# Adaptive-layernorm transformer block with causal attention and top-two mixture of experts

A Trainium2 kernel in raw Bass, and a series of changes to it. Each change is traced through the code, then its result is given.

Five engine programs run side by side and are ordered only by semaphores. In the first phase each program walks a list of numbered steps that pipelines eight batches: tables such as `AT` place each operation at a step, scores rotate through PSUM banks 0 to 2, and bank `M` serves most other products. Routing picks two experts per token, and each token is sent to `slots` as one row per picked expert that carries its gate and, in column `DEST`, the row of `picks` where its result belongs. In the second phase sixteen blocks of slots pass through the experts, `send` scatters the results into `picks`, and the vector engine adds both halves of `picks` to `xall`. The sync engine then stores `xall` to `out`.

## The inputs

The reference program's inputs, by name, type and shape:

~~~text
L0_attn_x: float32 [8, 512, 128]
L0_attn_Q: float32 [128, 16, 8]
L0_attn_K: float32 [128, 16, 8]
L0_attn_V: float32 [128, 16, 8]
L0_attn_O: float32 [128, 128]
L0_ffn_Wr: float32 [128, 8]
L0_ffn_br: float32 [8]
L0_ffn_W1: float32 [8, 128, 512]
L0_ffn_b1: float32 [8, 512]
L0_ffn_W2: float32 [8, 512, 128]
L0_ffn_b2: float32 [8, 128]
L0_c: float32 [8, 128]
L0_wmod: float32 [128, 768]
~~~

## The kernel

This version passes the check below. Parts that the changes do not touch are left out, as marked.

~~~python
from contextlib import ExitStack
import concourse.bass as bass
from concourse import mybir
F32 = mybir.dt.float32
BF16 = mybir.dt.bfloat16
U32 = mybir.dt.uint32
ALU = mybir.AluOpType
ACT = mybir.ActivationFunctionType
AX = mybir.AxisListType
P = 128
B, T, C, H = 8, 512, 128, 16
D = C // H
NT = T // P
N = B * T
E = 8
FF = 512
NF = FF // P
CAP = N * 2 // E
ROW = 2 * C + 2
MOD, H2, GATE, DEST = slice(0, C), slice(C, 2 * C), 2 * C, 2 * C + 1
FAR = 1.0e6
NEG = -3.0e38
EPS = 1e-5
SCALE = float(D) ** 0.5
HALVES = 2
HH = H // HALVES
ORDER = [0, 2, 4, 6, 1, 3, 5, 7]
PARTS = 3
QROWS = PARTS * D
SROWS = PARTS * QROWS
MROW = SROWS
LROWS = SROWS + PARTS
LOADS = 16 * 2 * PARTS
KPARTS = 2 * PARTS - 1
UNITS = ([(0, p, 1) for p in range(8)] + [(1, p, 1) for p in range(8)]
         + [(2, p, 2) for p in range(0, 8, 2)] + [(3, p, 4) for p in range(0, 8, 4)])
UH = len(UNITS)
UB = HALVES * UH
GROUPS = [range(0, 4), range(4, 8), range(8, 12), range(12, 16), range(16, 20), range(20, 22)]
GB = HALVES * len(GROUPS)
SRING = 3
TRING = 3
PRING = UH // 2
FILLS = 16
ZEROS = 8
FILL_AT = [UB + 42 + 6 * i for i in range(FILLS)] + [UB + 142 + 13 * i for i in range(ZEROS)]
def width(kind):
    return T - P * kind
def group_of(u):
    return [n for n, g in enumerate(GROUPS) if u in g][0]
def ring(s, n):
    return s % n if s < UB - UB % n else s - (UB - UB % n)
def ring_before(s, n):
    for back in range(1, UB):
        if ring((s - back) % UB, n) == ring(s, n):
            return (1, s - back + UB) if s < back else (0, s - back)
SCORE, SHIFT = UB, 88
OUT = SHIFT + UB
ROUTE = OUT + UB
LAST = ROUTE + 56
def due(n, g):
    b, s = divmod(n - g, UB)
    return b if s == 0 and 0 <= b < B else None
def unit(n, g):
    b, s = divmod(n - g, UB)
    return (b, s) if 0 <= b < B else (None, None)
PV_AT = [SHIFT + g for g in (8, 12, 13, 23, 23, 25, 27, 34, 34, 44, 45, 46)]
AT = {
    "stat1": 0, "mean1": 1, "dev1": 3, "norm1": 10, "h1_T": 15, "h1": 15, "q": 17, "q1": 18, "qr": 20, "q2": 21,
    "q3": 23, "k": 23, "k1": 22, "kr": 24, "k2": 27, "k3": 27, "v": 29, "v_copy": 29, "load0": 26, "load1": 48,
    "place": SCORE + 5, "n0": [SCORE + 23, SCORE + 25, SCORE + 25, SCORE + 26], "m0": SCORE + 35,
    "m0_copy": SCORE + 37, "mrow0": SCORE + 32, "n1": [SHIFT + 1, SHIFT + 2, SHIFT + 3, SHIFT + 4],
    "m1": SHIFT + 6, "m1_copy": SHIFT + 5, "mrow1": SHIFT + 7, "gate_wo": SHIFT + 24, "o0": SHIFT + 26,
    "o0_T": SHIFT + 31, "on0": [SHIFT + 33, SHIFT + 34, SHIFT + 34], "o1": OUT + 3, "o1_T": OUT + 8,
    "on1": [OUT + 7, OUT + 8, OUT + 8], "o_T": OUT + 13, "oT": OUT + 13, "proj": OUT + 25, "x1": OUT + 25,
    "gb": OUT + 10, "stat2": OUT + 26, "mean2": OUT + 26, "dev2": OUT + 28, "norm2": OUT + 35, "h2a": OUT + 44,
    "h2b": OUT + 45, "row_b": OUT + 40, "h2_T": OUT + 40, "h2": OUT + 39, "logit": OUT + 42, "gexp": ROUTE + 6,
    "rank": ROUTE + 11, "ids": ROUTE + 9, "qstore": 12, "kstore": 14,
}
R_LOG = 42
R_TOP1, R_LOG2, R_TOP2, R_GAP = (42, 42, 43, 43, 44), 45, (47, 47, 48, 48, 49), 50
R_SEL, R_SWAP, R_IDS, R_DEN, R_ONE, R_TWO, R_RANK = 51, 50, 54, 53, 54, 63, 54
SCATTER_AT = [ROUTE + g for g in (17, 21, 34, 34, 37, 47, 48, 52)]
M_USES = {
    "m1": ("m_copied", 2, 2), "o1_T": ("o_norm", 4, 4), "rank": ("r_carry", 1, 1), "o_T": ("oT_copied", 1, 1),
    "h1_T": ("h1_ready", 1, 1), "q": ("qr", 1, 1), "k": ("kr", 1, 1), "proj": ("x1_done", 1, 1),
    "v": ("v_copied", 1, 1), "o0_T": ("o_norm", 4, 2), "m0": ("m_copied", 2, 1), "h2_T": ("h2T_copied", 1, 1),
    "logit": ("r_log", 1, 1),
}
EARLY = 29
CLEAR, ROWS_OUT, MODULATE, REST = 47, 84, 26, 50
AHEAD = ("stat1", "mean1", "dev1", "norm1", "h1_T", "h1", "q", "q1", "qr", "q2", "q3", "k", "k1", "kr", "k2", "k3",
         "qstore", "kstore", "load0")
FIRST = {"v": 28, "v_copy": 28, "load1": AT["load0"] + 1}
def place(name, b):
    if b == 0 and name in FIRST:
        return FIRST[name]
    return AT[name] + UB * b - (EARLY if b == 1 and name in AHEAD else 0)
def at(n, name):
    for b in range(B):
        if place(name, b) == n:
            return b
    return None
# ... lines 104 to 110 left out
def adaln_moe_kernel(nc, x, wq, wk, wv, wo, wr, br, w1, b1, w2, b2, cT, wmod, out):
    ctx = ExitStack()
    with ctx:
        def sb(name, shape, dt=F32):
            return ctx.enter_context(nc.sbuf_tensor(name, shape, dt))
        def sem(name):
            return ctx.enter_context(nc.semaphore(name))
        modd = nc.dram_tensor("mod_dram", [B, 4 * C], F32).ap()
        qd = nc.dram_tensor("q_dram", [2, PARTS, P, T], BF16).ap()
        kd = nc.dram_tensor("k_dram", [2, KPARTS, P, T], BF16).ap()
        slots = nc.dram_tensor("slots_dram", [E * CAP, ROW], F32).ap()
        picks = nc.dram_tensor("picks_dram", [2 * N, C], F32).ap()
# ... lines 123 to 217 left out
        ps = ctx.enter_context(nc.psum_tensor("ps", [P, 8, T], F32))
        SB_, TB, OB, M = 0, SRING, SRING + TRING, SRING + TRING + 1
        mb = ps[:, M, :].bitcast(BF16)
        names = """maskrow_set x0_in x1_in x_in wqkv_in wo_in mod_w_in route_w_in b_in prefilled zeroed mod_stored modB_in
        c_exp c_set modT_mm modrow_mm mod_T mod_row mod_sgn mod_abs mod_max mod_out
        consts ident0 consts_b carry0 ones_set ones_in vpad_set
        s1_bn s1_var s1_v s1_rstd s1_norm s1_tr h1_ready
        q_mm k_mm v_mm v_copied q1 q2 q3 qr k1 k2 k3 kr v_placed
        q_stored k_stored half0_loaded0 half0_loaded1 half1_loaded0 half1_loaded1
        scored maxed n1 nr n2 n3 m_tr m_copied mrow0_in mrow1_in
        shifted expd masked pved o_copied o_tr o_rec o_norm oT_tr oT_copied proj_mm wo_ga x1_done
        s2_bn s2_var s2_v s2_rstd s2_norm h2_a h2_b rows_b h2T_tr h2T_copied logit_mm
        r_log r_top1 r_eq1 r_pick1 r_best1 r_swap r_hot1 r_log2 r_top2 r_eq2 r_pick2 r_best2 r_hot2 r_sel
        g_gap g_exp g_den g_one g_two id_set rank_mm r_rank r_carry r_prod r_myrank r_myslot
        r_over r_index scattered0 scattered1 sent_most id_next table_in
        w_in0 w_in1 slot_in0 slot_in1 slot_in2 slot_in3 slot_tr slot_T hid_mm hid_done y_mm y_add y_done dest_done
        picked0 picked1 gb_in0 gb_in1 x2_low x2 out_done""".split()
        S = {n: sem(n) for n in names}
        two_in = [sem(f"two_in{b}") for b in range(B)]
        low_in = [sem(f"low_in{b}") for b in range(0, B, 4)]
        block = ctx.enter_context(nc.Block())
        def earlier(b, back=1):
            return b >= back
        def down_bank(n, j):
            return (5, 6, 7, 4)[j] if n == 2 * E - 1 else 4 + n % 2
        @block.sync
        def _(sp):
            sp.dma_start(xall[:, 0], x[0].rearrange("(j p) c -> p j c", p=P)).then_inc(S["x0_in"], 16)
            sp.dma_start(wq_sb[:, :], wq).then_inc(S["wqkv_in"], 16)
            sp.dma_start(wk_sb[:, :], wk).then_inc(S["wqkv_in"], 16)
            sp.dma_start(wv_sb[:, :], wv).then_inc(S["wqkv_in"], 16)
            sp.dma_start(xall[:, 1], x[1].rearrange("(j p) c -> p j c", p=P)).then_inc(S["x1_in"], 16)
            sp.wait_ge(S["ones_set"], 1)
            for z in range(2):
                sp.dma_start(krows[MROW:LROWS, z].rearrange("p h (n m) -> p (h n) m", m=P),
                             onesb[0:PARTS, None, :].to_broadcast([PARTS, H * NT, P])).then_inc(S["ones_in"], 16)
            def load_rest():
                sp.dma_start(xall[:, 2:B], x[2:B].rearrange("b (j p) c -> p b j c", p=P)).then_inc(S["x_in"], 16)
                sp.dma_start(wo_sb[:, :], wo).then_inc(S["wo_in"], 16)
                sp.dma_start(wr_sb[:, :], wr).then_inc(S["route_w_in"], 16)
# ... lines 258 to 260 left out
            def store_modulation():
                sp.wait_ge(S["mod_out"], 3)
                sp.dma_start(modd, mrow).then_inc(S["mod_stored"], 16)
            def load_modulation():
                sp.wait_ge(S["mod_stored"], 16)
                sp.dma_start(modB[:, :, :], modd.partition_broadcast(P)).then_inc(S["modB_in"], 16)
# ... lines 267 to 294 left out
            def load_maxima(b, half):
                par, heads = b % 2, slice(half * HH, (half + 1) * HH)
                sp.wait_ge(S["m_copied"], 2 * b + half + 1)
                for i in range(PARTS):
                    sp.dma_start(qrows[MROW + i:MROW + i + 1, par, heads],
                                 mT[i * HH:(i + 1) * HH, half]).then_inc(S[f"mrow{half}_in"], 16)
# ... lines 301 to 308 left out
            def copy_row(b):
                sp.wait_ge(S["h2_b"], b + 1)
                if earlier(b, 2):
                    sp.wait_ge(S[f"scattered{b % 2}"], 16 * 2 * NT * (b // 2))
                sp.dma_start(rows[:, b % 2, 1, :, H2], rows[:, b % 2, 0, :, H2]).then_inc(S["rows_b"], 16)
# ... lines 314 to 350 left out
            def load_slots(n):
                if n >= 4:
                    sp.wait_ge(S["y_done"], NT * (n - 3))
                    sp.wait_ge(S["dest_done"], n - 3)
                sp.dma_start(slotin[:, n % 4], slots[n * T:(n + 1) * T, :].rearrange("(j p) c -> p j c", p=P))\
                  .then_inc(S[f"slot_in{n % 4}"], 16)
            def load_expert(e):
                if e >= 2:
                    sp.wait_ge(S["y_mm"], 2 * e - 2)
                sp.dma_start(w1_sb[:, e % 2], w1[e]).then_inc(S[f"w_in{e % 2}"], 16)
                sp.dma_start(w2_sb[:, e % 2], w2[e].rearrange("(k p) c -> p k c", p=P)).then_inc(S[f"w_in{e % 2}"], 16)
            sp.wait_ge(S["o_copied"], 2 * B)
            load_expert(0)
            load_expert(1)
            for par in range(2):
                sp.wait_ge(S[f"scattered{par}"], 16 * 2 * NT * (B // 2))
            for n in range(2 * E):
                load_slots(n)
                if n >= 4 and n % 2 == 0:
                    load_expert(n // 2)
            pv = picks.rearrange("(k b p j) c -> b k p j c", k=2, b=B, p=P)
            for k, e in ((0, E - 1), (1, E)):
                for par in range(2):
                    sp.wait_ge(S[f"picked{par}"], 16 * NT * e)
                for b in range(B):
                    sp.dma_start(two[:, b, k], pv[b, k]).then_inc(two_in[b] if k else low_in[b // 4], 16)
            for b in range(B):
                sp.wait_ge(S["x2"], b + 1)
                sp.dma_start(out[b].rearrange("(j p) c -> p j c", p=P), xall[:, b]).then_inc(S["out_done"], 16)
            sp.wait_ge(S["out_done"], 16 * B)
        @block.tensor
        def _(pe):
            mm = nc.tensor.matmul
            def idle_products(n, bank):
                for _ in range(n):
                    mm(ps[:, bank, :], onesb[:, :], onesb[:, None, :].to_broadcast([P, T // P, P]), start=True, stop=True)
            pe.wait_ge(S["ones_set"], 1)
            idle_products(10, SB_)
            pe.wait_ge(S["mod_w_in"], 32)
            pe.wait_ge(S["c_set"], 3)
            for j, z in enumerate((0, 1, 3, 4)):
                last = mm(ps[:, M, j * B:(j + 1) * B], wmod_sb[:, z * C:(z + 1) * C], csilu[:, :],
                          start=True, stop=True)
            last.then_inc(S["modT_mm"], 1)
            idle_products(7, SB_)
            pe.wait_ge(S["mod_T"], 4)
            pe.wait_ge(S["consts"], 7)
            pe.wait_ge(S["wqkv_in"], 48)
            def modulation_rows():
                mm(ps[0:B, OB, :], csilu[:, :], wmod_sb[:, 2 * C:6 * C], start=True, stop=True)\
                    .then_inc(S["modrow_mm"], 1)
            def m_free(name, b):
                use = m_before(name, b)
                if use:
                    pe.wait_ge(S[use[0]], use[1])
            def h1_T(b):
                pe.wait_ge(S["s1_norm"], NT * (b + 1))
                m_free("h1_T", b)
                for j in range(NT):
                    last = nc.tensor.transpose(ps[:, M, j * P:(j + 1) * P], l1[:, j, :], ident[:, :])
                last.then_inc(S["s1_tr"], 1)
            def queries(b):
                pe.wait_ge(S["h1_ready"], b + 1)
                m_free("q", b)
                mm(ps[:, M, :], wq_sb[:, :], h1T[:, :], start=True, stop=True).then_inc(S["q_mm"], 1)
            def keys(b):
                m_free("k", b)
                mm(ps[:, M, :], wk_sb[:, :], h1T[:, :], start=True, stop=True).then_inc(S["k_mm"], 1)
            def value_rows(b):
                m_free("v", b)
                for j in range(NT):
                    last = mm(ps[:, M, j * P:(j + 1) * P], h1T[:, j * P:(j + 1) * P], wv_sb[:, :],
                              start=True, stop=True)
                last.then_inc(S["v_mm"], 1)
# ... lines 425 to 431 left out
            def score(b, s):
                half, (kind, pos, nh) = s // UH, UNITS[s % UH]
                qb = NT - 1 - kind
                w = width(kind)
                if s % UH == 0:
                    pe.wait_ge(S[f"half{half}_loaded{b % 2}"], LOADS * (b // 2 + 1))
                back, before = ring_before(s, SRING)
                if not back or earlier(b):
                    pe.wait_ge(S["maxed"], UB * (b - back) + before + 1)
                bank = ps[:, SB_ + ring(s, SRING), :]
                for i in range(nh):
                    h = half * HH + pos + i
                    last = mm(bank[:, i * w:(i + 1) * w], qrows[0:SROWS, b % 2, h, qb * P:(qb + 1) * P],
                              krows[0:SROWS, b % 2, h, 0:w], start=(i == 0), stop=(nh == 1), skip_group_check=True)
                if nh == 1:
                    last.then_inc(S["scored"], 1)
                    return
                diag = bank[:, 0:nh * w].rearrange("p (n w) -> p n w", n=nh)[:, :, qb * P:w]
                mm(diag, identb[:, :], mask[:, 0:nh, :], start=False, stop=True,
                   skip_group_check=True).then_inc(S["scored"], 1)
# ... lines 452 to 487 left out
            def sums_T(b, half):
                pe.wait_ge(S["o_copied"], 2 * b + half + 1)
                m_free(f"o{half}_T", b)
                for j in range(NT):
                    last = nc.tensor.transpose(ps[:, M, j * P:(j + 1) * P], oS[:, half, j * P:(j + 1) * P],
                                               ident[:, :])
                last.then_inc(S["o_tr"], 1)
            def heads_T(b):
                pe.wait_ge(S["o_norm"], 4 * b + 4)
                m_free("o_T", b)
                for j in range(NT):
                    last = nc.tensor.transpose(ps[:, M, j * P:(j + 1) * P], on[:, j, :], ident[:, :])
                last.then_inc(S["oT_tr"], 1)
            def project(b):
# ... lines 502 to 507 left out
                last.then_inc(S["proj_mm"], 1)
            def h2_T(b):
                pe.wait_ge(S["s2_norm"], NT * (b + 1))
                m_free("h2_T", b)
                for j in range(NT):
                    last = nc.tensor.transpose(ps[:, M, j * P:(j + 1) * P], l2[:, j, :], ident[:, :])
                last.then_inc(S["h2T_tr"], 1)
            def logits(b):
                if not earlier(b):
                    pe.wait_ge(S["route_w_in"], 32)
                pe.wait_ge(S["h2T_copied"], b + 1)
                m_free("logit", b)
                for j in range(NT):
                    last = mm(ps[:, M, j * E:(j + 1) * E], h2T[:, j * P:(j + 1) * P], wr_sb[:, :],
                              start=True, stop=True)
                last.then_inc(S["logit_mm"], 1)
# ... lines 524 to 533 left out
            def step(n):
                b = at(n, "m1")
                if b is not None:
                    maxima_T(b, 1)
                b = at(n, "o1_T")
                if b is not None:
                    sums_T(b, 1)
                b = at(n, "rank")
                if b is not None:
                    ranks(b)
                b = at(n, "o_T")
                if b is not None:
                    heads_T(b)
                b = at(n, "h1_T")
                if b is not None:
                    h1_T(b)
                    if b < 2:
                        idle_products(4, SB_)
                b = at(n, "q")
                if b is not None:
                    queries(b)
                    if b < 2:
                        idle_products(5, SB_)
                b = at(n, "k")
                if b is not None:
                    keys(b)
                    if b == 0:
                        modulation_rows()
                b = at(n, "proj")
                if b is not None:
                    project(b)
                b = at(n, "v")
                if b is not None:
                    value_rows(b)
                    if not earlier(b):
                        idle_products(3, SB_)
                b = at(n, "o0_T")
                if b is not None:
                    sums_T(b, 0)
                b = at(n, "m0")
                if b is not None:
                    maxima_T(b, 0)
                b = at(n, "h2_T")
                if b is not None:
                    h2_T(b)
                b = at(n, "logit")
                if b is not None:
                    logits(b)
                b, s = unit(n, SCORE)
                if b is not None:
                    score(b, s)
                b, s = unit(n, SHIFT)
                if b is not None:
                    shifted(b, s)
                for z, g in enumerate(PV_AT):
                    b = due(n, g)
                    if b is not None:
                        values(b, z // len(GROUPS), z % len(GROUPS))
            for n in range(UB * (B - 1) + LAST):
                step(n)
            def up(n):
# ... lines 595 to 642 left out
        def _(act):
# ... lines 644 to 648 left out
            def h1_copy(b):
                if not earlier(b):
                    act.wait_ge(S["mod_T"], 4)
                act.wait_ge(S["s1_tr"], b + 1)
                fn(h1T[:, :], ps[:, M, :], ACT.Identity, bias=saT[:, b:b + 1],
                   scale=caT[:, b:b + 1]).then_inc(S["h1_ready"], 1)
            def first_part(b, z, part):
                act.wait_ge(S[z + "_mm"], b + 1)
                if earlier(b):
                    act.wait_ge(S[z + "_stored"], 16 * (PARTS if z == "q" else KPARTS) * b)
                fn(part[:, 0, :], ps[:, M, :], ACT.Copy).then_inc(S[z + "1"], 1)
            def second_part(b, z, z32, part):
                act.wait_ge(S[z + "r"], b + 1)
                if earlier(b):
                    act.wait_ge(S[z + "_stored"], 16 * (PARTS if z == "q" else KPARTS) * b)
                fn(part[:, 1, :], z32[:, :], ACT.Copy).then_inc(S[z + "2"], 1)
            def copy_values(b):
                act.wait_ge(S["v_mm"], b + 1)
                if earlier(b):
                    act.wait_ge(S["v_placed"], b)
                fn(vtmp[:, :, :], ps[:, M, :].rearrange("p (j c) -> p j c", j=NT), ACT.Copy)\
                    .then_inc(S["v_copied"], 1)
            def modulation_copy():
                act.wait_ge(S["modrow_mm"], 1)
                fn(mrow, ps[0:B, OB, :], ACT.Copy).then_inc(S["mod_row"], 1)
            def copy_maxima(b, half):
                act.wait_ge(S["m_tr"], 2 * b + half + 1)
                if earlier(b):
                    act.wait_ge(S[f"mrow{half}_in"], 48 * b)
                fn(mT[:, half, :], mb[0:PARTS * HH, 0:T], ACT.Copy).then_inc(S["m_copied"], 1)
# ... lines 679 to 691 left out
            def copy_sums(b, half):
                act.wait_ge(S["pved"], GB * b + len(GROUPS) * (half + 1))
                if earlier(b):
                    act.wait_ge(S["o_tr"], 2 * b + half - 1)
                fn(oS[:, half, :], ps[:, OB, :], ACT.Copy).then_inc(S["o_copied"], 1)
            def copy_heads(b):
                act.wait_ge(S["oT_tr"], b + 1)
                if earlier(b):
                    act.wait_ge(S["proj_mm"], b)
                fn(oT[:, :], ps[:, M, :], ACT.Copy).then_inc(S["oT_copied"], 1)
            def h2_copy(b):
                act.wait_ge(S["h2T_tr"], b + 1)
                if earlier(b):
                    act.wait_ge(S["logit_mm"], b)
                fn(h2T[:, :], ps[:, M, :], ACT.Identity, bias=sbT[:, b:b + 1],
                   scale=cbT[:, b:b + 1]).then_inc(S["h2T_copied"], 1)
            def gate_exp(b):
                act.wait_ge(S["g_gap"], b + 1)
                if earlier(b):
                    act.wait_ge(S["g_two"], b)
                fn(gexp[:, :], gap[:, :], ACT.Exp).then_inc(S["g_exp"], 1)
            def prefill(n):
                if n == 0:
# ... lines 715 to 774 left out
            act.wait_ge(S["g_two"], B)
            fn(gexp[:, 0:1], gexp[:, 0:1], ACT.Gelu).then_inc(S["table_in"], 1)
            def gelu(n, q, e):
                if not earlier(n):
# ... lines 779 to 788 left out
        def _(dve):
            tt, ts, red = nc.vector.tensor_tensor, nc.vector.tensor_scalar, nc.vector.tensor_reduce
            stt, cp = nc.vector.scalar_tensor_tensor, nc.vector.tensor_copy
            def modulation_columns():
                dve.wait_ge(S["c_exp"], 1)
                ts(csig[:, :], csig[:, :], 1.0, None, ALU.add).then_inc(S["c_set"], 1)
                dve.wait_ge(S["c_set"], 1)
                nc.vector.reciprocal(csig[:, :], csig[:, :]).then_inc(S["c_set"], 1)
                dve.wait_ge(S["c_set"], 2)
                dve.wait_ge(S["mod_w_in"], 32)
                tt(csilu[:, :], csig[:, :], cT_sb[:, :], ALU.mult).then_inc(S["c_set"], 1)
                dve.wait_ge(S["modT_mm"], 1)
                cp(saT[:, :], ps[:, M, 0:B]).then_inc(S["mod_T"], 1)
                ts(caT[:, :], ps[:, M, B:2 * B], 1.0, None, ALU.add).then_inc(S["mod_T"], 1)
                cp(sbT[:, :], ps[:, M, 2 * B:3 * B]).then_inc(S["mod_T"], 1)
                ts(cbT[:, :], ps[:, M, 3 * B:4 * B], 1.0, None, ALU.add).then_inc(S["mod_T"], 1)
                nc.vector.memset(carry[:, :], 0.0).then_inc(S["carry0"], 1)
                dve.wait_ge(S["carry0"], 1)
                dve.wait_ge(S["consts_b"], 1)
            def modulation_rows():
# ... lines 809 to 813 left out
                for n, (a, z) in enumerate(((0, C), (3 * C, 4 * C))):
                    tt(mrow[:, a:z], mrow[:, a:z], msgn[:, a:z], ALU.mult).then_inc(S["mod_abs"], 1)
                    dve.wait_ge(S["mod_abs"], n + 1)
                    ts(mrow[:, a:z], mrow[:, a:z], 0.25, None, ALU.max).then_inc(S["mod_max"], 1)
                    dve.wait_ge(S["mod_max"], n + 1)
                    tt(mrow[:, a:z], mrow[:, a:z], msgn[:, a:z], ALU.mult).then_inc(S["mod_out"], 1)
                ts(mrow[:, 2 * C:3 * C], mrow[:, 2 * C:3 * C], 1.0, None, ALU.add).then_inc(S["mod_out"], 1)
            def statistics(x_, z, stat):
                for j in range(NT):
                    last = nc.vector.bn_stats(stat[:, j, :], x_[:, j, :])
                last.then_inc(S[f"s{z}_bn"], 1)
# ... lines 825 to 838 left out
            def normalised(b, z, l_, x_, mv, rstd):
                dve.wait_ge(S[f"s{z}_rstd"], b + 1)
                if earlier(b):
                    dve.wait_ge(S["s1_tr" if z == 1 else "h2T_tr"], b)
                    if z == 2:
                        dve.wait_ge(S["h2_a"], b)
# ... lines 845 to 847 left out
            def rest(b, z, z32, part):
                dve.wait_ge(S[z + "1"], b + 1)
                if earlier(b):
                    dve.wait_ge(S[z + "3"], b)
                tt(z32[:, :], ps[:, M, :], part[:, 0, :], ALU.subtract).then_inc(S[z + "r"], 1)
            def maximum(b, s):
                half, (kind, pos, nh) = s // UH, UNITS[s % UH]
# ... lines 855 to 858 left out
                if nh == 1:
                    if not earlier(b) and s == 0:
                        dve.wait_ge(S["maskrow_set"], 2)
                    nc.vector.tensor_tensor_reduce(
                        ps[:, SB_ + ring(s, SRING), 0:w], ps[:, SB_ + ring(s, SRING), 0:w], maskrow[:, T - w:T], -1.0, -NEG,
                        ALU.add, ALU.min, negmax[:, half, NT - 1 - kind, pos:pos + 1]).then_inc(S["maxed"], 1)
                    return
                red(negmax[:, half, NT - 1 - kind, pos:pos + nh],
                    ps[:, SB_ + ring(s, SRING), 0:nh * w].rearrange("p (n w) -> p n w", n=nh),
                    AX.X, ALU.max, negate=True).then_inc(S["maxed"], 1)
            def split_maxima(b, half, n):
                z = 2 * b + half
                def part(i):
                    return mparts[:, half, :, i, :]
                if n == 0:
                    dve.wait_ge(S["maxed"], UB * b + UH * (half + 1))
                    if earlier(b):
                        dve.wait_ge(S["m_tr"], z - 1)
                    cp(part(0), negmax[:, half]).then_inc(S["n1"], 1)
                if n == 1:
                    dve.wait_ge(S["n1"], z + 1)
                    tt(negrest[:, half], negmax[:, half], part(0), ALU.subtract).then_inc(S["nr"], 1)
                if n == 2:
                    dve.wait_ge(S["nr"], z + 1)
                    cp(part(1), negrest[:, half]).then_inc(S["n2"], 1)
                if n == 3:
                    dve.wait_ge(S["n2"], z + 1)
                    tt(part(2), negrest[:, half], part(1), ALU.subtract).then_inc(S["n3"], 1)
            def normalise(b, half, n):
                z = 2 * b + half
# ... lines 889 to 904 left out
            def add_projection(b):
                dve.wait_ge(S["proj_mm"], b + 1)
                tt(xall[:, b], ps[:, M, :].rearrange("p (j c) -> p j c", j=NT), xall[:, b], ALU.add)\
                    .then_inc(S["x1_done"], 1)
            def second_statistics(b):
                dve.wait_ge(S["x1_done"], b + 1)
                if earlier(b):
                    dve.wait_ge(S["s2_var"], b)
                statistics(xall[:, b], 2, l2b)
            def over_experts(v):
                return v.unsqueeze(2).to_broadcast([P, NT, E])
            def over_tiles(v):
                return v.unsqueeze(1).to_broadcast([P, NT, E])
            def route(b, s):
                u = b % 2
                if s == R_LOG:
# ... lines 921 to 923 left out
                    tt(lg[:, :, :], ps[:, M, 0:NT * E].rearrange("p (j e) -> p j e", j=NT),
                       over_tiles(br_sb[:, :]), ALU.add).then_inc(S["r_log"], 1)
                for k, (s0, src) in enumerate(((R_TOP1, lg), (R_TOP2, lg2))):
                    z = str(k + 1)
# ... lines 928 to 937 left out
                    if s == s0[2]:
                        dve.wait_ge(S["r_eq" + z], b + 1)
                        tt(pick[:, :, :], eq[:, :, :], over_tiles(erev[:, :]), ALU.mult).then_inc(S["r_pick" + z], 1)
                    if s == s0[3]:
                        dve.wait_ge(S["r_pick" + z], b + 1)
# ... lines 943 to 952 left out
                if s == R_LOG2:
                    dve.wait_ge(S["r_hot1"], b + 1)
                    stt(lg2[:, :, :], hot[:, 0], NEG, lg[:, :, :], ALU.mult, ALU.add).then_inc(S["r_log2"], 1)
                if s == R_GAP:
                    dve.wait_ge(S["r_top2"], b + 1)
                    if earlier(b):
                        dve.wait_ge(S["g_exp"], b)
                    tt(gap[:, :], top[:, 1, :], top[:, 0, :], ALU.subtract).then_inc(S["g_gap"], 1)
                if s == R_SEL:
                    dve.wait_ge(S["r_hot2"], b + 1)
                    if earlier(b):
                        dve.wait_ge(S["rank_mm"], b)
                    tt(sel[:, :, :], hot[:, 0], hot[:, 1], ALU.add).then_inc(S["r_sel"], 1)
                if s == R_SWAP:
                    dve.wait_ge(S["r_best2"], b + 1)
                    if earlier(b):
                        dve.wait_ge(S["id_set"], 2 * b)
                    tt(swap[:, :], best[:, 1, :], best[:, 0, :], ALU.is_gt).then_inc(S["r_swap"], 1)
                if s == R_IDS:
                    dve.wait_ge(S["r_swap"], b + 1)
# ... lines 973 to 975 left out
                    for k in range(2):
                        stt(rows[:, u, k, :, DEST], swap[:, :], float(N - 2 * N * k), tokid[:, k, :],
                            ALU.mult, ALU.add).then_inc(S["id_set"], 1)
                if s == R_DEN:
                    dve.wait_ge(S["g_exp"], b + 1)
                    ts(gden[:, :], gexp[:, :], 1.0, None, ALU.add).then_inc(S["g_den"], 1)
                if s == R_ONE:
                    dve.wait_ge(S["g_den"], b + 1)
# ... lines 984 to 986 left out
                if s == R_TWO:
                    dve.wait_ge(S["g_one"], b + 1)
                    tt(rows[:, u, 1, :, GATE], gexp[:, :], rows[:, u, 0, :, GATE], ALU.mult).then_inc(S["g_two"], 1)
                if s == R_RANK:
                    dve.wait_ge(S["rank_mm"], b + 1)
# ... lines 992 to 994 left out
                    tt(rank[:, :, :], ps[:, M, 0:NT * E].rearrange("p (j e) -> p j e", j=NT),
                       over_tiles(carry[:, :]), ALU.add).then_inc(S["r_rank"], 1)
                    dve.wait_ge(S["r_rank"], b + 1)
                    tt(carry[:, :], ps[:, M, NT * E:(NT + 1) * E], carry[:, :], ALU.add)\
# ... lines 999 to 1006 left out
                if s == R_RANK + 2:
                    dve.wait_ge(S["r_prod"], b + 1)
                    if earlier(b):
                        dve.wait_ge(S["r_over"], b)
                        dve.wait_ge(S["r_myslot"], b)
                    red(myrank[:, :, :], prod[:, :, :, :], AX.X, ALU.add).then_inc(S["r_myrank"], 1)
                if s == R_RANK + 3:
                    dve.wait_ge(S["r_myrank"], b + 1)
# ... lines 1015 to 1081 left out
            def slots_copy(n):
                dve.wait_ge(S["slot_tr"], n + 1)
                if n >= 2:
                    dve.wait_ge(S["hid_mm"], NF * (n - 1))
                cp(slotT[:, n % 2, :], ps[:, 6, :]).then_inc(S["slot_T"], 1)
                if n >= 4:
                    dve.wait_ge(S[f"picked{n % 2}"], 16 * NT * (n // 2 - 1))
                cp(dest[:, n % 4, :], slotin[:, n % 4, :, DEST]).then_inc(S["dest_done"], 1)
            def add_bias(n):
# ... lines 1091 to 1093 left out
                tt(ysum, ps[:, 4 + n % 2, :].rearrange("p (j c) -> p j c", j=NT),
                   b2_sb[:, n // 2:n // 2 + 1, :].to_broadcast([P, NT, C]), ALU.add).then_inc(S["y_add"], 1)
                dve.wait_ge(S["y_add"], n + 1)
            def add_bias_of(n, j):
                dve.wait_ge(S["y_mm"], n + j + 1)
                if j == 0:
                    dve.wait_ge(S["y_done"], NT * n)
                tt(ysum[:, j], ps[:, down_bank(n, j), j * P:(j + 1) * P], b2_sb[:, n // 2], ALU.add)\
                    .then_inc(S["y_add"], 1)
                dve.wait_ge(S["y_add"], n + j + 1)
            def gated(n, j):
                stt(yout[:, n % 2, j], ysum[:, j], slotin[:, n % 4, j, GATE:GATE + 1], slotin[:, n % 4, j, MOD],
                    ALU.mult, ALU.mult).then_inc(S["y_done"], 1)
            def finish(n):
                if n == 2 * E - 1:
                    dve.wait_ge(S[f"picked{n % 2}"], 16 * NT * (n // 2))
                    for j in range(NT):
                        add_bias_of(n, j)
                        gated(n, j)
                    return
                add_bias(n)
                if n >= 2:
                    dve.wait_ge(S[f"picked{n % 2}"], 16 * NT * (n // 2))
                for j in range(NT):
                    gated(n, j)
            def add(b, k):
                if k:
                    dve.wait_ge(two_in[b], 16)
                    dve.wait_ge(S["x2_low"], b + 1)
                elif b % 4 == 0:
                    dve.wait_ge(low_in[b // 4], 16 * 4)
                tt(xall[:, b], xall[:, b], two[:, b, k], ALU.add).then_inc(S["x2" if k else "x2_low"], 1)
            dve.wait_ge(S["b_in"], 32)
            slots_copy(0)
            slots_copy(1)
            for n in range(2 * E):
                if n + 2 < 2 * E:
                    slots_copy(n + 2)
                finish(n)
            for k in range(2):
                for b in range(B):
                    add(b, k)
        @block.gpsimd
        def _(pool):
            sel_, tt, ts = nc.gpsimd.affine_select, nc.gpsimd.tensor_tensor, nc.gpsimd.tensor_scalar
            ms = nc.gpsimd.memset
            ms(ident[:, :], 0.0).then_inc(S["ident0"], 1)
            ms(identb[:, :], 0.0).then_inc(S["ident0"], 1)
            ms(mask[:, :, :], 0.0).then_inc(S["ident0"], 1)
            ms(upper[:, :], 1.0).then_inc(S["ident0"], 1)
            ms(empty[:, :], 0.0).then_inc(S["ident0"], 1)
            ms(onesb[:, :], 1.0).then_inc(S["ones_set"], 1)
            ms(vhalf[:, :], -0.5).then_inc(S["consts"], 1)
            ms(zeros[:, :], 0.0).then_inc(S["consts"], 1)
            pool.wait_ge(S["ident0"], 5)
            ms(empty[:, DEST:DEST + 1], FAR).then_inc(S["consts"], 1)
            sel_(out=ident[:, :], in_=ident[:, :], compare_op=ALU.not_equal, fill=1.0, base=0,
                 pattern=[[-1, P]], channel_multiplier=1).then_inc(S["consts"], 1)
            sel_(out=identb[:, :], in_=identb[:, :], compare_op=ALU.not_equal, fill=1.0, base=0,
                 pattern=[[-1, P]], channel_multiplier=1).then_inc(S["consts"], 1)
            ms(maskrow[:, :], 0.0).then_inc(S["maskrow_set"], 1)
            pool.wait_ge(S["maskrow_set"], 1)
            sel_(out=maskrow[:, T - P:T], in_=maskrow[:, T - P:T], compare_op=ALU.is_ge, fill=NEG, base=0,
                 pattern=[[-1, P]], channel_multiplier=1).then_inc(S["maskrow_set"], 1)
            sel_(out=mask[:, :, :], in_=mask[:, :, :], compare_op=ALU.is_ge, fill=NEG, base=0,
                 pattern=[[0, 4], [-1, P]], channel_multiplier=1).then_inc(S["consts"], 1)
            sel_(out=upper[:, :], in_=upper[:, :], compare_op=ALU.is_gt, fill=0.0, base=0,
                 pattern=[[1, P]], channel_multiplier=-1).then_inc(S["consts"], 1)
            nc.gpsimd.iota(erev[:, :], [[-1, E]], base=E, channel_multiplier=0,
                           allow_small_or_imprecise_dtypes=True).then_inc(S["consts_b"], 1)
            nc.gpsimd.iota(tokid[:, :, :], [[N, 2], [1, NT]], base=0, channel_multiplier=NT,
                           allow_small_or_imprecise_dtypes=True).then_inc(S["id_next"], 1)
            def clear_values():
                ms(vpad[:, :, :, :, :], 0.0).then_inc(S["vpad_set"], 1)
                pool.wait_ge(S["vpad_set"], 1)
                vslot = vpad[:, :, :, :, :].rearrange("p a j (x i) c -> p (a j x) i c", i=2)
                for i in range(2):
                    ms(vslot[:, :, i, (D + 1) * i + D], 1.0).then_inc(S["vpad_set"], 1)
            def deviation(b, z, mv, v, rstd):
                pool.wait_ge(S[f"s{z}_var"], b + 1)
                ts(v[:, :], mv[:, :, 1], EPS, None, ALU.add).then_inc(S[f"s{z}_v"], 1)
                pool.wait_ge(S[f"s{z}_v"], b + 1)
                if earlier(b):
                    pool.wait_ge(S[f"s{z}_norm"], NT * b)
                tt(rstd[:, :], v[:, :], vhalf[:, :], ALU.pow).then_inc(S[f"s{z}_rstd"], 1)
            def third_part(b, z, z32, part):
                pool.wait_ge(S[z + "2"], b + 1)
                if earlier(b):
                    pool.wait_ge(S[z + "_stored"], 16 * (PARTS if z == "q" else KPARTS) * b)
                tt(part[:, 2, :], z32[:, :], part[:, 1, :], ALU.subtract).then_inc(S[z + "3"], 1)
            def gate_projection(b):
                if earlier(b):
                    pool.wait_ge(S["proj_mm"], b)
                else:
                    pool.wait_ge(S["wo_in"], 16)
                    pool.wait_ge(S["modB_in"], 16)
                tt(wo_ga[:, :], wo_sb[:, :], modB[:, b, 0:C], ALU.mult).then_inc(S["wo_ga"], 1)
            def place_values(b):
                par = b % 2
# ... lines 1193 to 1202 left out
            def causal(b, s):
# ... lines 1204 to 1207 left out
                sel_(out=blk, in_=blk, compare_op=ALU.is_ge, fill=0.0, base=0,
                     pattern=[[0, nh], [1, P]], channel_multiplier=-1).then_inc(S["masked"], 1)
            def h2_scale(b):
                pool.wait_ge(S["s2_norm"], NT * (b + 1))
# ... lines 1212 to 1215 left out
            def h2_add(b):
# ... lines 1217 to 1220 left out
                tt(rows[:, b % 2, 0, :, H2], h2[:, :, :],
                   modB[:, b:b + 1, C:2 * C].to_broadcast([P, NT, C]), ALU.add).then_inc(S["h2_b"], 1)
            def next_ids(b):
                pool.wait_ge(S["id_set"], 2 * (b + 1))
                ts(tokid[:, :, :], tokid[:, :, :], float(T), None, ALU.add).then_inc(S["id_next"], 1)
            def scatter(b, n):
                u, (k, j) = b % 2, divmod(n, NT)
# ... lines 1228 to 1241 left out
            def step(n):
# ... lines 1243 to 1272 left out
                if b is not None:
                    causal(b, s)
                for z, g in enumerate(SCATTER_AT):
                    b = due(n, g)
                    if b is not None:
                        scatter(b, z)
            for n in range(UB * (B - 1) + LAST):
                step(n)
            def send(n):
                if not earlier(n):
                    pool.wait_ge(S["zeroed"], 16 * ZEROS)
                pool.wait_ge(S["dest_done"], n + 1)
                for j in range(NT):
                    pool.wait_ge(S["y_done"], NT * n + j + 1)
                    pool.indirect_dma_start(picks, bass.IndirectOffsetOnAxis(dest[:, n % 4, j:j + 1], 0),
                                            yout[:, n % 2, j, :], None, bounds_check=2 * N - 1,
                                            oob_is_err=False).then_inc(S[f"picked{n % 2}"], 16)
            for n in range(2 * E):
                send(n)
def kernel(L0_attn_x, L0_attn_Q, L0_attn_K, L0_attn_V, L0_attn_O, L0_ffn_Wr, L0_ffn_br, L0_ffn_W1,
           L0_ffn_b1, L0_ffn_W2, L0_ffn_b2, L0_c, L0_wmod):
    import numpy as np
    import concourse.bacc as bacc
    from concourse.bass_utils import run_bass_kernel_spmd
    heads = [half * HH + h for half in range(HALVES) for h in ORDER]
    def by_position(w):
        return np.asarray(w)[:, heads, :].transpose(0, 2, 1).reshape(C, C)
    arrays = {
        "x": L0_attn_x,
        "wq": by_position(L0_attn_Q),
        "wk": by_position(L0_attn_K),
        "wv": np.asarray(L0_attn_V).reshape(C, C),
        "wo": L0_attn_O,
        "wr": L0_ffn_Wr,
        "br": L0_ffn_br,
        "w1": L0_ffn_W1,
        "b1": np.asarray(L0_ffn_b1).reshape(E * NF, P).transpose(1, 0),
        "w2": L0_ffn_W2,
        "b2": L0_ffn_b2,
        "cT": np.asarray(L0_c).transpose(1, 0),
        "wmod": L0_wmod,
    }
    arrays = {"in_" + n: np.ascontiguousarray(a) for n, a in arrays.items()}
    nc = bacc.Bacc("TRN2", target_bir_lowering=False, num_devices=1)
    aps = [nc.dram_tensor(n, a.shape, mybir.dt.from_np(a.dtype), kind="ExternalInput").ap()
           for n, a in arrays.items()]
    out = nc.dram_tensor("out_0", (B, T, C), F32, kind="ExternalOutput").ap()
    adaln_moe_kernel(nc, *aps, out)
    r = run_bass_kernel_spmd(nc, [arrays], core_ids=[0])
    return r.results[0]["out_0"]
~~~

## The check

Each version is built for the chip and then run in the instruction-level simulator with its race detector on. The run must end, and the outputs must be finite and agree with the reference within bounds. A version can fail by a data race (a PSUM bank conflict among them), a semaphore race, a deadlock, NaN or inf, wrong values, a read of memory that it has not written, or a refusal by the build. The simulator fills memory that was never written with NaN and refuses most reads of bytes that still belong to an earlier tile.

## Change 1, to the kernel above

~~~diff
--- before.py
+++ after.py
@@ -552,8 +552,6 @@
                 b = at(n, "q")
                 if b is not None:
                     queries(b)
-                    if b < 2:
-                        idle_products(5, SB_)
                 b = at(n, "k")
                 if b is not None:
                     keys(b)
@@ -565,8 +563,6 @@
                 b = at(n, "v")
                 if b is not None:
                     value_rows(b)
-                    if not earlier(b):
-                        idle_products(3, SB_)
                 b = at(n, "o0_T")
                 if b is not None:
                     sums_T(b, 0)
@@ -579,6 +575,9 @@
                 b = at(n, "logit")
                 if b is not None:
                     logits(b)
+                if n == SCORE:
+                    pe.wait_ge(S["k3"], 1)
+                    idle_products(8, SB_)
                 b, s = unit(n, SCORE)
                 if b is not None:
                     score(b, s)
~~~

The change removes the idle products after `queries` and `value_rows`, and issues eight into bank `SB_` at step `SCORE` after a wait on `k3`. Two things are to be checked: whether the first increment of `k3` depends only on tensor-engine work issued before that wait, and whether bank `SB_` holds no live scores when the products write it and the first `score` overwrites what they leave.

For batch 0, `third_part` increments `k3` after `k2`, `second_part` increments `k2` after `kr`, `rest` increments `kr` after `k1`, and `first_part` increments `k1` after `k_mm`. `earlier(0)` is false, so no store count joins this chain. `k_mm` comes from `keys(0)`, which the tensor engine issues at step 23, and `SCORE` is `UB` = 44. The chain therefore needs no tensor work queued less than 21 steps before the wait. `AT` places `k1`, `kr`, `k2` and `k3` at steps 22 to 27, so what their engines hold ahead of them comes before step 44 as well. The removed products carried no `then_inc`, so no count changes.

`SB_` is bank 0. `unit(n, SCORE)` yields no batch below step 44, and within step 44 the eight products stand before the first `score`, so bank 0 holds no scores when they write it. The branch is entered once, since `n` takes the value 44 once.

Unit 0 is (0, 0, 1): `ring(0, SRING)` is 0, `w` is 512, and its matmul has `start=True` over 128 partitions. It overwrites the whole bank, and the Trainium skill's TensorE page states that matmuls complete in program order. `scored` is attached to that matmul, behind the products.

Verdict: it passes the check.

Result: the version passed the check.

## Change 2, to the kernel above

~~~diff
--- before.py
+++ after.py
@@ -43,6 +43,7 @@
 PRING = UH // 2
 FILLS = 16
 ZEROS = 8
+SUMS = 4
 FILL_AT = [UB + 42 + 6 * i for i in range(FILLS)] + [UB + 142 + 13 * i for i in range(ZEROS)]
 def width(kind):
     return T - P * kind
@@ -231,9 +232,8 @@
         g_gap g_exp g_den g_one g_two id_set rank_mm r_rank r_carry r_prod r_myrank r_myslot
         r_over r_index scattered0 scattered1 sent_most id_next table_in
         w_in0 w_in1 slot_in0 slot_in1 slot_in2 slot_in3 slot_tr slot_T hid_mm hid_done y_mm y_add y_done dest_done
-        picked0 picked1 gb_in0 gb_in1 x2_low x2 out_done""".split()
+        picked0 picked1 gb_in0 gb_in1 x2_low out_done summed""".split()
         S = {n: sem(n) for n in names}
-        two_in = [sem(f"two_in{b}") for b in range(B)]
         low_in = [sem(f"low_in{b}") for b in range(0, B, 4)]
         block = ctx.enter_context(nc.Block())
         def earlier(b, back=1):
@@ -368,16 +368,15 @@
                 load_slots(n)
                 if n >= 4 and n % 2 == 0:
                     load_expert(n // 2)
-            pv = picks.rearrange("(k b p j) c -> b k p j c", k=2, b=B, p=P)
-            for k, e in ((0, E - 1), (1, E)):
-                for par in range(2):
-                    sp.wait_ge(S[f"picked{par}"], 16 * NT * e)
-                for b in range(B):
-                    sp.dma_start(two[:, b, k], pv[b, k]).then_inc(two_in[b] if k else low_in[b // 4], 16)
+            low = picks.rearrange("(k b j p) c -> k b p j c", k=2, b=B, p=P)[0]
+            for par in range(2):
+                sp.wait_ge(S[f"picked{par}"], 16 * NT * (E - 1))
             for b in range(B):
-                sp.wait_ge(S["x2"], b + 1)
+                sp.dma_start(two[:, b, 0], low[b]).then_inc(low_in[b // 4], 16)
+            for b in range(B):
+                sp.wait_ge(S["x2_low"], b + 1)
                 sp.dma_start(out[b].rearrange("(j p) c -> p j c", p=P), xall[:, b]).then_inc(S["out_done"], 16)
-            sp.wait_ge(S["out_done"], 16 * B)
+            sp.wait_ge(S["summed"], 16 * SUMS)
         @block.tensor
         def _(pe):
             mm = nc.tensor.matmul
@@ -1116,13 +1115,10 @@
                     dve.wait_ge(S[f"picked{n % 2}"], 16 * NT * (n // 2))
                 for j in range(NT):
                     gated(n, j)
-            def add(b, k):
-                if k:
-                    dve.wait_ge(two_in[b], 16)
-                    dve.wait_ge(S["x2_low"], b + 1)
-                elif b % 4 == 0:
+            def add_low(b):
+                if b % 4 == 0:
                     dve.wait_ge(low_in[b // 4], 16 * 4)
-                tt(xall[:, b], xall[:, b], two[:, b, k], ALU.add).then_inc(S["x2" if k else "x2_low"], 1)
+                tt(xall[:, b], xall[:, b], two[:, b, 0], ALU.add).then_inc(S["x2_low"], 1)
             dve.wait_ge(S["b_in"], 32)
             slots_copy(0)
             slots_copy(1)
@@ -1130,9 +1126,8 @@
                 if n + 2 < 2 * E:
                     slots_copy(n + 2)
                 finish(n)
-            for k in range(2):
-                for b in range(B):
-                    add(b, k)
+            for b in range(B):
+                add_low(b)
         @block.gpsimd
         def _(pool):
             sel_, tt, ts = nc.gpsimd.affine_select, nc.gpsimd.tensor_tensor, nc.gpsimd.tensor_scalar
@@ -1161,7 +1156,7 @@
                  pattern=[[1, P]], channel_multiplier=-1).then_inc(S["consts"], 1)
             nc.gpsimd.iota(erev[:, :], [[-1, E]], base=E, channel_multiplier=0,
                            allow_small_or_imprecise_dtypes=True).then_inc(S["consts_b"], 1)
-            nc.gpsimd.iota(tokid[:, :, :], [[N, 2], [1, NT]], base=0, channel_multiplier=NT,
+            nc.gpsimd.iota(tokid[:, :, :], [[N, 2], [P, NT]], base=0, channel_multiplier=1,
                            allow_small_or_imprecise_dtypes=True).then_inc(S["id_next"], 1)
             def clear_values():
                 ms(vpad[:, :, :, :, :], 0.0).then_inc(S["vpad_set"], 1)
@@ -1289,6 +1284,13 @@
                                             oob_is_err=False).then_inc(S[f"picked{n % 2}"], 16)
             for n in range(2 * E):
                 send(n)
+            pool.wait_ge(S["out_done"], 16 * B)
+            for par in range(2):
+                pool.wait_ge(S[f"picked{par}"], 16 * NT * E)
+            total = out.rearrange("b t c -> (b t) c").rearrange("(z n m) c -> z n (m c)", z=SUMS, m=NT)
+            high = picks[N:2 * N, :].rearrange("(z n m) c -> z n (m c)", z=SUMS, m=NT)
+            for z in range(SUMS):
+                pool.dma_start(total[z], high[z], accum_op=ALU.add, max_dma_last_dim=8192).then_inc(S["summed"], 16)
 def kernel(L0_attn_x, L0_attn_Q, L0_attn_K, L0_attn_V, L0_attn_O, L0_ffn_Wr, L0_ffn_br, L0_ffn_W1,
            L0_ffn_b1, L0_ffn_W2, L0_ffn_b2, L0_c, L0_wmod):
     import numpy as np
~~~

The change stores `xall` with only the low picks added, adds the high half of `picks` into `out` by four accumulating DMAs, and renumbers `tokid`. Two things are to be checked: whether the waits on `out_done`, `picked0` and `picked1` cover every write that those DMAs depend on, and whether `tokid`, `low`, `high` and `total` place each token at the same row.

`send` issues four scatters for each of sixteen blocks, eight blocks per parity, so `picked0` and `picked1` each end at 16·4·8 = 512, the count that gpsimd waits for. `out_done` receives eight stores, 128, also the awaited count, and each store follows `x2_low` from `add_low`. The Trainium skill's DMA page says that an accumulating DMA needs earlier DMAs on its bytes to have landed, which the full count shows. Those stores need `picked` at 448, the count that the kernel above already uses for the low half, met by sends already queued ahead of gpsimd's wait, so no circle forms. The four sums touch separate blocks of 1024 rows, and sync ends only at `summed` = 64.

`tokid` gives partition p and tile j the value 128j + p, `next_ids` adds 512 per batch, and `swap` selects the half. `low` is split as "(k b j p) c", so `two` at p, j receives row 512b + 128j + p, the token that `xall` holds there.

`high` row r is `picks` row 4096 + r. `total` row r is row r of `out` flattened, and both are cut by the same "(z n m) c". Token 128j + p of batch b has r = 512b + 128j + p in both.

Verdict: it passes the check.

Result: the version passed the check.

## Change 3, on top of change 2

~~~diff
--- before.py
+++ after.py
@@ -1156,7 +1156,7 @@
                  pattern=[[1, P]], channel_multiplier=-1).then_inc(S["consts"], 1)
             nc.gpsimd.iota(erev[:, :], [[-1, E]], base=E, channel_multiplier=0,
                            allow_small_or_imprecise_dtypes=True).then_inc(S["consts_b"], 1)
-            nc.gpsimd.iota(tokid[:, :, :], [[N, 2], [P, NT]], base=0, channel_multiplier=1,
+            nc.gpsimd.iota(tokid[:, :, :], [[N, 2], [1, NT]], base=0, channel_multiplier=NT,
                            allow_small_or_imprecise_dtypes=True).then_inc(S["id_next"], 1)
             def clear_values():
                 ms(vpad[:, :, :, :, :], 0.0).then_inc(S["vpad_set"], 1)
~~~

The change makes the `iota` that fills `tokid` number tokens as four times the partition plus the tile, leaving the accumulating DMAs into `out` in place. Two things are to be checked: whether each row that `low` brings into `two` belongs to the token at that partition and tile of `xall`, and whether each row of `high` belongs to the token at the same row of `total`.

The `iota` now gives partition p and tile j the value 4p + j, so with `next_ids` a token's `DEST` is 512b + 4p + j, plus 4096 in the high half. `low` is split as "(k b j p) c" and brings row 512b + 128j + p to partition p and tile j of `two`. `xall` holds token 128j + p there. Token 1 of batch 0, at p = 1 and j = 0, has its row at 4, while row 1 arrives for it. Row 1 was written for p = 0, j = 1, which is token 128. `add_low` adds that row to token 1.

`total` row r is row r of `out` flattened, which is token r of batch 0 for r below 512. `high` row r is `picks` row 4096 + r. For r = 1 that row again belongs to token 128, and the accumulating DMA adds it to token 1.

The numberings agree only where 127j = 3p, at tokens 0 and 511 of a batch. Ids stay distinct and the waits keep their counts, so nothing stalls, and the other 510 tokens of each batch receive both contributions from another token.

Verdict: it gives wrong values.

Result: the version gave wrong values.

~~~text
output 0 (8, 512, 128): relative error 6.617e-01 (under 2e-2 is asked for); farthest at (0, 103, 5): 2.4459147453308105 for -2.397693634033203
~~~
